# Start-up of the cross-attention pipeline: first-sequence weight preparation, constant and mask loads, and PE keep-awake work rescheduled across engines

A Trainium2 kernel in raw Bass, reviewed for correctness before it was run.

## The reference

~~~python
import numpy as np
import jax
import jax.numpy as jnp
def _softmax(x, axis=-1):
    return jax.nn.softmax(x, axis=axis)
def _gelu(x):
    return jax.nn.gelu(x, approximate=True)
def _silu(x):
    return jax.nn.silu(x)
def _sigmoid(x):
    return jax.nn.sigmoid(x)
def _layernorm(x, axis=-1, eps=1e-05):
    m = jnp.mean(x, axis=axis, keepdims=True)
    v = jnp.var(x, axis=axis, keepdims=True)
    return (x - m) / jnp.sqrt(v + eps)
def _scatter_add(tgt, idx, src, axis=0):
    return tgt.at[idx].add(src)
def _segment_sum(src, seg, n):
    return jax.ops.segment_sum(src, seg, n)
kernel_name = 'mk_xattn_seq_d1_seqx_r2_0bd140'
def setup_inputs(seed: int=0):
    np.random.seed(seed)
    _w = jnp.asarray
    def _rec_inputs():
        import jax
        import jax.numpy as jnp
        _rk = jax.random.key(seed)
        x = -0.0005207 + 1.001 * jax.random.normal(jax.random.fold_in(_rk, 1), (16, 512, 512), jnp.float32)
        _lenS = 512 - jax.random.randint(jax.random.fold_in(_rk, 7), (16,), 0, max(1, 512 // 4) + 1, jnp.int32)
        _lenS2 = 512 - jax.random.randint(jax.random.fold_in(_rk, 8), (16,), 0, max(1, 512 // 4) + 1, jnp.int32)
        _ctx_1024P = jax.random.normal(jax.random.fold_in(_rk, 11), (16, 16, 512), jnp.float32)
        _ctx_1024c = jax.random.dirichlet(jax.random.fold_in(_rk, 511), 0.3 * jnp.ones((16,), jnp.float32), (16, 512))
        _ctx_1024t = jnp.einsum('bsk,bkd->bsd', _ctx_1024c, _ctx_1024P)
        _ctx_1024t = _ctx_1024t * jax.lax.rsqrt(jnp.mean(jnp.square(_ctx_1024t)) + 1e-12) * 0.953939
        ctx_1024 = -1.39393e-06 + 0.999914 * (_ctx_1024t + 0.3 * jax.random.normal(jax.random.fold_in(_rk, 611), (16, 512, 512), jnp.float32))
        _validS = jnp.arange(512)[None, :] < _lenS[:, None]
        _validS2 = jnp.arange(512)[None, :] < _lenS2[:, None]
        _causal = jnp.tril(jnp.ones((512, 512), dtype=bool))
        mask_BxSxS2_ik1 = jnp.where(jnp.broadcast_to(_validS2[:, None, :], (16, 512, 512)), 1, 0).astype(jnp.int32)
        return (x, ctx_1024, mask_BxSxS2_ik1)
    x, ctx_1024, mask_BxSxS2_ik1 = _rec_inputs()
    def _L0_xattn_setup():
        import jax, jax.numpy as jnp
        import numpy as np
        H = 512
        NH = 16
        HD = H // NH
        EPS = 1e-05
        def _split_heads(x, B, L):
            return x.reshape(B, L, NH, HD).transpose(0, 2, 1, 3)
        key = jax.random.key(seed)
        ks = jax.random.split(key, 16)
        B, LQ, LK = (2, 512, 1024)
        s = 1.0 / np.sqrt(H)
        inp = {'query': jax.random.normal(ks[0], (B, LQ, H), jnp.float32), 'key': jax.random.normal(ks[1], (B, LK, H), jnp.float32), 'value': jax.random.normal(ks[2], (B, LK, H), jnp.float32), 'mask': jax.random.randint(ks[3], (B, LQ, LK), 0, 2, jnp.int32), 'Wq': jax.random.normal(ks[4], (H, H), jnp.float32) * s, 'bq': jnp.zeros((H,), jnp.float32), 'Wk': jax.random.normal(ks[5], (H, H), jnp.float32) * s, 'bk': jnp.zeros((H,), jnp.float32), 'Wv': jax.random.normal(ks[6], (H, H), jnp.float32) * s, 'bv': jnp.zeros((H,), jnp.float32), 'Wo': jax.random.normal(ks[7], (H, H), jnp.float32) * s, 'bo': jnp.zeros((H,), jnp.float32), 'ln_g': jnp.ones((H,), jnp.float32), 'ln_b': jnp.zeros((H,), jnp.float32)}
        return inp
    _L0_xattn_all = _L0_xattn_setup()
    _L0_xattn_in = {k: v for k, v in _L0_xattn_all.items() if k in ('Wq', 'bq', 'Wk', 'bk', 'Wv', 'bv', 'Wo', 'bo', 'ln_g', 'ln_b')}
    del _L0_xattn_all
    return {'x': x, 'ctx_1024': ctx_1024, 'mask_BxSxS2_ik1': mask_BxSxS2_ik1, 'L0_xattn_Wq': _L0_xattn_in['Wq'], 'L0_xattn_bq': _L0_xattn_in['bq'], 'L0_xattn_Wk': _L0_xattn_in['Wk'], 'L0_xattn_bk': _L0_xattn_in['bk'], 'L0_xattn_Wv': _L0_xattn_in['Wv'], 'L0_xattn_bv': _L0_xattn_in['bv'], 'L0_xattn_Wo': _L0_xattn_in['Wo'], 'L0_xattn_bo': _L0_xattn_in['bo'], 'L0_xattn_ln_g': _L0_xattn_in['ln_g'], 'L0_xattn_ln_b': _L0_xattn_in['ln_b']}
def reference(x, ctx_1024, mask_BxSxS2_ik1, L0_xattn_Wq, L0_xattn_bq, L0_xattn_Wk, L0_xattn_bk, L0_xattn_Wv, L0_xattn_bv, L0_xattn_Wo, L0_xattn_bo, L0_xattn_ln_g, L0_xattn_ln_b):
    import jax
    import jax.numpy as jnp
    def _L0_xattn_ref(query, key, value, mask, Wq, bq, Wk, bk, Wv, bv, Wo, bo, ln_g, ln_b):
        import jax, jax.numpy as jnp
        import numpy as np
        H = 512
        NH = 16
        HD = H // NH
        EPS = 1e-05
        def _split_heads(x, B, L):
            return x.reshape(B, L, NH, HD).transpose(0, 2, 1, 3)
        B, LQ, _ = query.shape
        LK = key.shape[1]
        Q = _split_heads(query @ Wq.T + bq, B, LQ)
        K = _split_heads(key @ Wk.T + bk, B, LK)
        V = _split_heads(value @ Wv.T + bv, B, LK)
        scores = jnp.einsum('bhqd,bhkd->bhqk', Q, K) / np.sqrt(HD)
        scores = jnp.where(mask[:, None, :, :] == 0, jnp.float32(-1000000000.0), scores)
        attn = jax.nn.softmax(scores, axis=-1)
        ctx = jnp.einsum('bhqk,bhkd->bhqd', attn, V)
        ctx = ctx.transpose(0, 2, 1, 3).reshape(B, LQ, H)
        out = ctx @ Wo.T + bo
        x = out + query
        mu = jnp.mean(x, axis=-1, keepdims=True)
        var = jnp.mean(jnp.square(x - mu), axis=-1, keepdims=True)
        return (x - mu) / jnp.sqrt(var + EPS) * ln_g + ln_b
    x = _L0_xattn_ref(x, ctx_1024, ctx_1024, mask_BxSxS2_ik1, L0_xattn_Wq, L0_xattn_bq, L0_xattn_Wk, L0_xattn_bk, L0_xattn_Wv, L0_xattn_bv, L0_xattn_Wo, L0_xattn_bo, L0_xattn_ln_g, L0_xattn_ln_b)
    return x
_drawn_inputs = setup_inputs
def setup_inputs(seed=0):
    import zlib
    import numpy as np
    out = dict(_drawn_inputs(seed))
    spreads = {'L0_xattn_bq': (0.0, 0.435),
     'L0_xattn_bk': (0.0, 0.8),
     'L0_xattn_bv': (0.0, 0.1),
     'L0_xattn_bo': (0.0, 0.1),
     'L0_xattn_ln_g': (1.0, 0.2),
     'L0_xattn_ln_b': (0.0, 0.1)}
    factors = {}
    for name, (base, spread) in spreads.items():
        noise = np.random.default_rng([zlib.crc32(name.encode()), seed]).standard_normal(out[name].shape)
        drawn = base * np.exp(spread * noise) if base else spread * noise
        out[name] = jnp.asarray(drawn.astype(out[name].dtype))
    for name, factor in factors.items():
        out[name] = (out[name] * factor).astype(out[name].dtype)
    return out
~~~

## The kernel before

This version passed the check below.

Parts that the change does not touch are left out, as marked.

~~~python
from contextlib import ExitStack
import concourse.bass as bass
from concourse import mybir
FP32 = mybir.dt.float32
FP32R = mybir.dt.float32r
BF16 = mybir.dt.bfloat16
INT32 = mybir.dt.int32
ALU = mybir.AluOpType
ACT = mybir.ActivationFunctionType
AX = mybir.AxisListType
NB = 16
L = 512
H = 512
P = 128
NH = 16
D = H // NH
HG = P // D
NG = NH // HG
NC = L // P
NK = H // P
EPS = 1e-5
SCALE = float(D) ** -0.5
MASKED = float(2 ** 60)
ROOT = float(2 ** 30)
LOWEST = -3.0e38
FULL = 16
UPS = NG * NC
UNITS = NB * UPS
GROUPS = NB * NG
LOOK = 6
START = -15
END = UNITS + 2
LAST = GROUPS - 1
SS, PS, CS, RAW, WS = 3, 3, 5, 7, 2
MADE = 4
KEPT = 4
STACKED = 3 * FULL
ROWS_IN = 2 * FULL
class Plan:
    SLOT = {0: ("K", 0, 3), 1: ("Q", 0, 3), 2: ("O", -1, 0), 3: ("O", -1, 1),
            4: ("O", -1, 2), 5: ("K", 1, 0), 6: ("Q", 1, 0), 7: ("O", -1, 3),
            8: ("K", 1, 1), 9: ("Q", 1, 1), 10: ("V", 1, 0), 11: ("K", 1, 2),
            12: ("Q", 1, 2), 13: ("V", 1, 1), 14: ("V", 1, 2), 15: ("V", 1, 3)}
    CASTS = {1: ((0, 0), (0, 1)), 2: ((0, 2), (0, 3)), 3: ((1, 0), (1, 1)), 4: ((1, 2), (1, 3))}
    SPLITS = {3: ((0, 0), (0, 1)), 4: ((0, 2), (0, 3), (1, 0), (1, 1)), 5: ((1, 2), (1, 3))}
    MASKS = {12: 0, 13: 1, 14: 2, 15: 3}
    INVERSE, NORMED, SCALED = (3, 5, 4, 5), (4, 8, 8, 6), (6, 9, 9, 9)
    def __init__(self):
        self.at, self.no, self.qk, self.v, self.o, self.unit = {}, {}, {}, {}, {}, {}
        self.qk_list = []
        for y in range(START, END):
            kind, seq, n = self.SLOT[y % UPS]
            seq += y // UPS
            if not 0 <= seq < NB:
                continue
            tile = (kind, seq, n)
            self.at[y], self.unit[tile] = tile, y
            self.no[tile] = len(self.no)
            if kind in "QK":
                self.qk[tile] = len(self.qk_list)
                self.qk_list.append(tile)
            else:
                kinds = self.v if kind == "V" else self.o
# ... lines 64 to 79 left out
    def stack_group(self, y):
        g, k = divmod(y + 8, NC)
        return g if k == 0 and 0 <= g < GROUPS else None
    def mask(self, y):
        s, kc = (y + 4) // UPS, self.MASKS.get(y % UPS)
        return ("M", s, kc) if kc is not None and 0 <= s < NB else None
# ... lines 86 to 100 left out
PLAN = Plan()
def cast_no(seq, use, t):
    return 2 * NK * seq + use * NK + t
def xattn_program(nc, x, xT, cT, mask, WqT, WkT, WvT, WoT, bq, bk, bv, bo, ln_g, ln_b, out):
    w_scratch = nc.dram_tensor("w_scratch", (2 * NG, P, 2, NK, P), FP32, kind="Internal").ap()
    stack_scratch = nc.dram_tensor("stack_scratch", (2, KEPT, 2, P, L), FP32, kind="Internal").ap()
    max_scratch = nc.dram_tensor("max_scratch", (2, HG, 2, HG, NC, D), FP32, kind="Internal").ap()
    with ExitStack() as ctx:
        def sb(name, shape, dt=FP32):
            return ctx.enter_context(nc.sbuf_tensor(name, shape, dt))
        def banks(name, n):
            return ctx.enter_context(nc.psum_tensor(name, [P, n, L], FP32))
# ... lines 113 to 147 left out
        def sem(name):
            return ctx.enter_context(nc.semaphore(name))
# ... lines 150 to 188 left out
        eps_added, rstd_ready = sem("eps_added"), sem("rstd_ready")
        shift_ready = sem("shift_ready")
        row_normed, row_scaled, row_done = sem("row_normed"), sem("row_scaled"), sem("row_done")
        def raw_no(seq, use, t):
            return 3 * NK * seq + use * NK + t
        def raw_wait(eng, seq, use, t):
            n = raw_no(seq, use, t)
            eng.wait_ge(raw_loaded[n % RAW], FULL * (n // RAW + 1))
        wk_raw = probs[:, 0].rearrange("p t (n c) -> p t n c", n=NG)
        wq_raw = probs[:, 1].rearrange("p t (n c) -> p t n c", n=NG)
        def by_tile(t):
            return t.rearrange("p n (t c) -> p t n c", t=NK).bitcast(FP32R)
        def last_bank(n):
            other = 1 - PLAN.ring["S", LAST] % 2
            return (proj_bank[:, 0], ring[:, other], exp_banks[:, 2], exp_banks[:, 3])[n]
        def bank(tile):
            return (ctx_bank if tile in PLAN.second_bank else proj_bank)[:, 0]
        block = ctx.enter_context(nc.Block())
        @block.sync
        def _(sp):
            def load_weight(w, dst, done):
                sp.dma_start(dst, w.rearrange("(t p) n -> p t n", p=P)).then_inc(done, FULL)
            def load_raw(seq, use, t):
                n = raw_no(seq, use, t)
                before = n - RAW
# ... lines 214 to 219 left out
                dst = raw[:, n % RAW] if use < 2 else raw[:, n % RAW].bitcast(INT32)
                sp.dma_start(dst, (cT, xT, mask)[use][seq, t * P:(t + 1) * P, :]).then_inc(
                    raw_loaded[n % RAW], FULL)
            def scratch(w, parts, split, done):
# ... lines 224 to 227 left out
            def load_weights(tile):
                i = PLAN.qk[tile]
                if i < MADE:
                    return
                sp.wait_ge(proj_done, PLAN.no[PLAN.qk_list[i - WS]] + 1)
                sp.wait_ge(wk_scratch if tile[0] == "K" else wq_scratch, 2 * FULL)
                w = (0 if tile[0] == "K" else NG) + tile[2]
                sp.dma_start(w_tile[:, i % WS].bitcast(FP32), w_scratch[w]).then_inc(
                    w_loaded[i % WS], FULL)
            def load_row(tile):
# ... lines 238 to 255 left out
            for dst, src in ((bk_s, bk), (bq_s, bq)):
                sp.dma_start(dst[:, :], src).then_inc(qk_bias_loaded, FULL)
            load_raw(0, 1, NK - 1)
            load_weight(WvT, probs[:, 2], wv_loaded)
# ... lines 260 to 271 left out
            def stack(kind, g):
                if g >= SS:
                    sp.wait_ge(scored, 2 * NC * (g - SS + 1))
                elif g == 2:
                    sp.wait_ge(wk_scratch, 2 * FULL)
                sp.wait_ge(halves_kept, 2 * FULL * (PLAN.qk[kind, g // NG, g % NG] + 1))
                dst, done = (q_stack, q_stacked) if kind == "Q" else (k_stack, k_stacked)
                kept = stack_scratch[0 if kind == "Q" else 1, g % KEPT]
                for part, src in enumerate((0, 1, 0) if kind == "Q" else (0, 0, 1)):
                    sp.dma_start(
                        dst[part * D:(part + 1) * D, g % SS * HG:(g % SS + 1) * HG, :].bitcast(FP32),
                        kept[src].rearrange("(h d) n -> d h n", d=D)).then_inc(done[g % SS], FULL)
            def turn_mask(s, kc):
                sp.wait_ge(bias_ready, (s + 1) * NC)
                if s >= 1:
# ... lines 287 to 295 left out
                if g >= SS:
                    sp.wait_ge(scored, 2 * NC * (g - SS + 1))
                sp.dma_start(max_scratch[g % 2].rearrange("b a h c i -> (b a h c) i"),
                             max_turns[:, :]).then_inc(max_stored, FULL)
                sp.wait_ge(max_stored, FULL * (g + 1))
                for part in range(2):
                    row = q_stack[3 * D + part:3 * D + part + 1, g % SS * HG:(g % SS + 1) * HG, :]
                    sp.dma_start(
                        row.bitcast(FP32).rearrange("p h (c b i) -> p (h c) b i", c=NC, b=HG),
                        max_scratch[g % 2, :, part:part + 1].rearrange("b a h c i -> a (h c) b i")
                    ).then_inc(max_loaded[g % SS], FULL)
            for y in range(START, END):
                if y == -8:
                    load_weight(WoT, wo[:, :, :], wo_loaded)
                    for dst, src in ((bv_s, bv), (bo_all, bo), (g_all, ln_g), (b_all, ln_b)):
                        sp.dma_start(dst[:, :], src).then_inc(consts_loaded, FULL)
                    scratch(0, (ctxT[:, 0:NG], q_stack[:, 2 * HG:3 * HG].bitcast(FP32)), wk_split,
                            wk_scratch)
                if PLAN.stack_group(y):
                    stack("K", PLAN.stack_group(y))
                    stack("Q", PLAN.stack_group(y))
                if PLAN.max_group(y) is not None:
                    move_maxes(PLAN.max_group(y))
                tile = PLAN.tile(y - 1)
                if tile and tile[0] in "QK":
                    keep_halves(tile)
                    if PLAN.qk[tile] < 2:
                        stack(tile[0], 0)
                if y == -7:
                    scratch(1, (total[:, :, :], rows[:, :, :]), wq_split, wq_scratch)
                tile = PLAN.tile(y + (1 if y < -4 else 2))
                if tile and tile[0] in "QK":
                    load_weights(tile)
                tile = PLAN.tile(y + 4)
                if tile and tile[0] == "O":
                    load_row(tile)
                seq, at = y // UPS + 1, y % UPS
                if at == 3 and 0 < seq < NB:
                    load_raw(seq, 1, 3)
                if at == 5 and 0 < seq < NB:
                    for t in range(3):
                        load_raw(seq, 2, t)
                if at == 6 and seq > 0:
                    if seq < NB:
                        load_raw(seq, 2, 3)
                    if seq + 1 < NB:
                        for t in range(3):
                            load_raw(seq + 1, 0, t)
                if at == 8 and 0 < seq and seq + 1 < NB:
                    load_raw(seq + 1, 0, 3)
                if y == -4:
                    for t in range(NK):
                        load_raw(1, 0, t)
                    for t in range(3):
                        load_raw(1, 1, t)
                if at == 11 and seq > 0 and seq + 1 < NB:
                    for t in range(3):
                        load_raw(seq + 1, 1, t)
                if PLAN.mask(y):
                    turn_mask(*PLAN.mask(y)[1:])
                for tile in PLAN.rows_due(y - 1, PLAN.SCALED):
                    store_row(tile)
                if y == UNITS - 2:
                    for n in range(NC - 1):
                        load_row(("O", NB - 1, n))
            load_row(("O", NB - 1, NC - 1))
            for n in range(NC):
                store_row(("O", NB - 1, n))
            for n in range(NC):
                sp.wait_ge(rows_stored[n], FULL * NB)
        @block.gpsimd
        def _(pool):
            nc.gpsimd.memset(eps_t[:, :], EPS).then_inc(consts_made, 1)
            nc.gpsimd.memset(half_t[:, :], -0.5).then_inc(consts_made, 1)
            nc.gpsimd.memset(ones[:, :], 1.0).then_inc(consts_made, 1)
            nc.gpsimd.memset(masked_t[:, :], MASKED).then_inc(consts_made, 1)
            def split_lo(seq, use, t):
                n = cast_no(seq, use, t)
                hi, lo = ((c_hi, c_lo), (x_hi, x_lo))[use]
                pool.wait_ge(hi_split, n + 1)
                nc.gpsimd.tensor_tensor(lo[:, t], raw[:, raw_no(seq, use, t) % RAW],
                                        hi[:, t].bitcast(FP32), ALU.subtract).then_inc(lo_split, 1)
            def add_probs(g, k):
                u = g * NC + k
                pool.wait_ge(exps, 2 * u + 2)
                if k == 1:
                    if g >= 1:
                        pool.wait_ge(ring_filled, PLAN.ring["S", g - 1] + 1)
                    else:
                        pool.wait_ge(wq_scratch, 2 * FULL)
                    first = probs[:, (u - 1) % PS]
                else:
                    pool.wait_ge(adds, 4 * g + 1)
                    first = total[:, :, :]
                nc.gpsimd.tensor_tensor(total[:, :, :], first, probs[:, u % PS],
                                        ALU.add).then_inc(adds, 1)
            def add_half(g, wave):
                u = g * NC + 3
                heads = slice(2 - 2 * wave, 4 - 2 * wave)
                pool.wait_ge(exps, 2 * u + wave + 1)
                pool.wait_ge(adds, 4 * g + 2)
                nc.gpsimd.tensor_tensor(total[:, heads], total[:, heads], probs[:, u % PS, heads],
                                        ALU.add).then_inc(adds, 1)
            def split_max(g):
                pool.wait_ge(ring_free, PLAN.ring["A", g, NC - 1, HG - 1] + 1)
                if g >= 1:
                    pool.wait_ge(max_turned, g)
                nc.gpsimd.tensor_copy(max_parts[:, 0], maxes[:, g % 2]).then_inc(max_rounded, 1)
                pool.wait_ge(max_rounded, g + 1)
                nc.gpsimd.tensor_tensor(max_parts[:, 1], maxes[:, g % 2],
                                        max_parts[:, 0].bitcast(FP32),
                                        ALU.subtract).then_inc(max_split, 1)
            def inverse_deviation(tile):
                n = PLAN.o[tile]
                at = slice(n % NC, n % NC + 1)
                pool.wait_ge(row_moments, n + 1)
                if n >= NC:
                    pool.wait_ge(row_normed, n - NC + 1)
                nc.gpsimd.tensor_tensor(rstd[:, at], moments[:, n % NC, 1:2], eps_t[:, :],
                                        ALU.add).then_inc(eps_added, 1)
                pool.wait_ge(eps_added, n + 1)
                nc.gpsimd.tensor_tensor(rstd[:, at], rstd[:, at], half_t[:, :],
                                        ALU.pow).then_inc(rstd_ready, 1)
                pool.wait_ge(rstd_ready, n + 1)
                nc.gpsimd.tensor_scalar(shift[:, at], moments[:, n % NC, 0:1], rstd[:, at], -1.0,
                                        ALU.mult, ALU.mult).then_inc(shift_ready, 1)
            def scale_row(tile):
                n = PLAN.o[tile]
                pool.wait_ge(row_normed, n + 1)
                if n == 0:
                    pool.wait_ge(consts_loaded, 4 * FULL)
                nc.gpsimd.tensor_tensor(rows[:, n % NC], rows[:, n % NC], g_all[:, :],
                                        ALU.mult).then_inc(row_scaled, 1)
                pool.wait_ge(row_scaled, n + 1)
                nc.gpsimd.tensor_tensor(rows[:, n % NC], rows[:, n % NC], b_all[:, :],
                                        ALU.add).then_inc(row_done, 1)
            def low_weights(src, hi, lo, done):
                pool.wait_ge(done, 1)
                nc.gpsimd.tensor_tensor(lo, src, hi.bitcast(FP32), ALU.subtract).then_inc(done, 1)
            for y in range(START, END):
                if y == -10:
                    low_weights(wk_raw, by_tile(ctxT[:, 0:NG]), by_tile(q_stack[:, 2 * HG:3 * HG]),
                                wk_split)
                    low_weights(wq_raw, by_tile(total[:, :, :]), by_tile(rows[:, :, :]), wq_split)
                if PLAN.max_group(y) is not None:
                    split_max(PLAN.max_group(y))
                for tile in PLAN.rows_due(y, PLAN.INVERSE):
                    inverse_deviation(tile)
                for cast in PLAN.casts(y, PLAN.SPLITS):
                    split_lo(*cast)
                g, k = divmod(y - 1, NC)
                if k in (1, 2) and 0 <= g < LAST:
                    add_probs(g, k)
                    if k == 2:
                        add_half(g, 0)
                        add_half(g, 1)
                for tile in PLAN.rows_due(y, PLAN.SCALED):
                    scale_row(tile)
            for n in range(NC):
                m = PLAN.o["O", NB - 1, n]
                pool.wait_ge(bo_ready, 1)
                pool.wait_ge(rows_loaded[n], FULL * (m // NC + 1))
                nc.gpsimd.tensor_tensor(rows[:, n], rows[:, n], bo_all[:, :],
                                        ALU.add).then_inc(tail_biased, 1)
            for n in range(NC):
                inverse_deviation(("O", NB - 1, n))
        @block.scalar
        def _(act):
            def seed(u, wave):
                s, kc = u // UPS, u % NC
                if u % UPS < NC:
                    act.wait_ge(mask_turned[kc], FULL * NC * (s + 1))
                if u >= 1:
                    act.wait_ge(exps, 2 * u - 1 + wave)
                else:
                    act.wait_ge(banks_written, 1)
                    act.wait_ge(bo_ready, 1)
                nc.scalar.activation(exp_banks[:, 2 - 2 * wave:4 - 2 * wave, :],
                                     biasT[:, kc:kc + 1, :].to_broadcast([P, 2, L]),
                                     ACT.Copy, scale=-1.0).then_inc(seeded, 1)
            def convert_mask(s, c):
                words = raw[:, raw_no(s, 2, c) % RAW]
                raw_wait(act, s, 2, c)
                nc.scalar.activation(words, words.bitcast(INT32), ACT.Square,
                                     scale=ROOT).then_inc(mask_scaled, 1)
                act.wait_ge(mask_scaled, s * NC + c + 1)
                if s >= 1:
                    act.wait_ge(ring_free, PLAN.ring["A", s * NG - 1, c, HG - 1] + 1)
                    act.wait_ge(mask_turned[NC - 1], FULL * NC * s)
                nc.scalar.activation(bias[:, c], words, ACT.Relu, bias=masked_t[:, 0:1],
                                     scale=-1.0).then_inc(bias_ready, 1)
            def exp(u, wave):
                act.wait_ge(scored, 2 * u + wave + 1)
                if u >= PS and wave == 0:
                    g, kc = divmod(u - PS, NC)
                    act.wait_ge(ctx_mm, u - PS + (2 if g == LAST else 1))
                    if g == LAST:
                        pass
                    elif kc == NC - 1:
                        act.wait_ge(adds, 4 * g + 4)
                    else:
                        act.wait_ge(adds, 4 * g + max(kc, 1))
                nc.scalar.activation(probs[:, u % PS, 2 - 2 * wave:4 - 2 * wave, :],
                                     exp_banks[:, 2 - 2 * wave:4 - 2 * wave, :],
                                     ACT.Exp).then_inc(exps, 1)
            def evacuate(tile):
                kind, seq, n = tile
                act.wait_ge(proj_done, PLAN.no[tile] + 1)
                if kind == "V":
                    m = seq * NC + n
                    if m >= 5:
                        s, kc = divmod(m - 5, NC)
                        act.wait_ge(ctx_mm, s * UPS + 3 * NC + kc + 1)
                    nc.scalar.copy(v[:, m % 5], bank(tile)).then_inc(v_out, 1)
                else:
                    b_ = bq_s if kind == "Q" else bk_s
                    i = PLAN.qk[tile]
                    if i:
                        act.wait_ge(halves_kept, 2 * FULL * i)
                    if i < 2:
                        act.wait_ge(*((bq_scaled, 1) if kind == "Q" else (qk_bias_loaded, 2 * FULL)))
                    nc.scalar.activation(qk_hi[:, :], bank(tile), ACT.Identity,
                                         bias=b_[:, n:n + 1]).then_inc(hi_out, 1)
            def normalise_row(tile):
                n = PLAN.o[tile]
                act.wait_ge(shift_ready, n + 1)
                nc.scalar.activation(rows[:, n % NC], rows[:, n % NC], ACT.Identity,
                                     bias=shift[:, n % NC:n % NC + 1],
                                     scale=rstd[:, n % NC:n % NC + 1]).then_inc(row_normed, 1)
            def cast(seq, use, t):
                raw_wait(act, seq, use, t)
                if seq:
                    act.wait_ge(proj_done, PLAN.no["KQ"[use], seq - 1, NG - 1] + 1)
                nc.scalar.copy((c_hi, x_hi)[use][:, t], raw[:, raw_no(seq, use, t) % RAW]
                               ).then_inc(hi_split, 1)
            act.wait_ge(consts_made, 4)
            nc.scalar.copy(warm[:, :], eps_t[:, :]).then_inc(table_loaded, 1)
            for y in range(START, END):
                for wave in range(2):
# ... lines 535 to 538 left out
                    tile = PLAN.tile(y - 1)
                    if wave == 0 and tile and tile[0] != "O":
                        evacuate(tile)
                if y == -10:
                    act.wait_ge(wk_loaded, FULL)
                    nc.scalar.copy(by_tile(ctxT[:, 0:NG]), wk_raw).then_inc(wk_split, 1)
                    act.wait_ge(wq_scaled, 1)
                    nc.scalar.copy(by_tile(total[:, :, :]), wq_raw).then_inc(wq_split, 1)
                for c in PLAN.casts(y, PLAN.CASTS):
                    cast(*c)
                for tile in PLAN.rows_due(y, PLAN.NORMED):
                    normalise_row(tile)
                s, c = divmod(y + 9, UPS)
                if c < NC and 0 <= s < NB:
                    convert_mask(s, c)
            for n in range(NC):
                normalise_row(("O", NB - 1, n))
        @block.vector
        def _(dve):
            def make_weights(tile):
                i = PLAN.qk[tile]
                src = (wq_raw if tile[0] == "Q" else wk_raw)[:, :, tile[2]]
                if i >= WS:
                    dve.wait_ge(proj_done, PLAN.no[PLAN.qk_list[i - WS]] + 1)
                nc.vector.tensor_copy(w_tile[:, i % WS, 0], src).then_inc(first_hi, 1)
                dve.wait_ge(first_hi, i + 1)
                nc.vector.tensor_tensor(w_tile[:, i % WS, 1], src,
                                        w_tile[:, i % WS, 0].bitcast(FP32),
                                        ALU.subtract).then_inc(first_lo, 1)
            def split(src, hi, lo, done):
                nc.vector.tensor_copy(hi, src).then_inc(done, 1)
                dve.wait_ge(done, 1)
                nc.vector.tensor_tensor(lo, src, hi.bitcast(FP32), ALU.subtract).then_inc(done, 1)
            nc.vector.memset(k_stack[3 * D:3 * D + 2, :, :].bitcast(FP32),
                             -1.0).then_inc(minus_ones, 1)
            dve.wait_ge(wk_loaded, FULL)
            make_weights(("K", 0, 0))
            dve.wait_ge(qk_bias_loaded, 2 * FULL)
            nc.vector.tensor_scalar(bq_s[:, :], bq_s[:, :], SCALE, None,
                                    ALU.mult).then_inc(bq_scaled, 1)
            dve.wait_ge(wq_loaded, FULL)
            nc.vector.tensor_scalar(probs[:, 1], probs[:, 1], SCALE, None,
                                    ALU.mult).then_inc(wq_scaled, 1)
            dve.wait_ge(wq_scaled, 1)
            make_weights(("Q", 0, 0))
            def prologue(y):
                if y == -9:
                    make_weights(("K", 0, 1))
                if y == -8:
                    make_weights(("Q", 0, 1))
                    dve.wait_ge(wv_loaded, FULL)
                    split(probs[:, 2], wv_hi[:, :, :], wv_lo[:, :, :], wv_split)
                if y == -6:
                    dve.wait_ge(consts_loaded, 4 * FULL)
                    nc.vector.tensor_copy(recipT[:, :, :], bv_s[:, :].unsqueeze(2).to_broadcast(
                        [P, NG, P])).then_inc(bv_wide, 1)
                if y == -3:
                    dve.wait_ge(bv_wo, 1)
                    nc.vector.tensor_tensor(bo_all[:, :], exp_banks[:, 0], bo_all[:, :],
                                            ALU.add).then_inc(bo_ready, 1)
            def row_max(y, h):
                item = PLAN.score(y, h)
                if not item:
                    return
                _, g, c, _ = item
                n = PLAN.ring[item]
                dve.wait_ge(ring_filled, n + 1)
                if g % NG == 0:
                    dve.wait_ge(bias_ready, g // NG * NC + c + 1)
                if g >= 2 and c == 0 and h == 0:
                    dve.wait_ge(max_split, g - 1)
                nc.vector.tensor_tensor_reduce(
                    out=ring[:, n % 2], in0=ring[:, n % 2], in1=bias[:, c], scale=1.0,
                    scalar=LOWEST, op0=ALU.subtract, op1=ALU.max,
# ... lines 613 to 619 left out
            def bias_output(tile):
                m = PLAN.o[tile]
                dve.wait_ge(proj_done, PLAN.no[tile] + 1)
                nc.vector.tensor_tensor(proj_bank[:, 0], proj_bank[:, 0], bo_all[:, :],
                                        ALU.add).then_inc(o_biased, 1)
            def finish_tile(tile):
# ... lines 626 to 632 left out
                elif kind != "V":
                    dve.wait_ge(hi_out, PLAN.qk[tile] + 1)
                    nc.vector.scalar_tensor_tensor(
                        out=qk_lo[:, :], in0=bank(tile),
                        scalar=(bq_s if kind == "Q" else bk_s)[:, n:n + 1],
                        in1=qk_hi[:, :].bitcast(FP32), op0=ALU.add,
                        op1=ALU.subtract).then_inc(lo_out, 1)
            def turn_sums(g):
                n = PLAN.ring["S", g]
# ... lines 642 to 657 left out
            def normalise_ctx(g):
# ... lines 659 to 661 left out
                if g >= CS:
                    dve.wait_ge(proj_done, PLAN.no["O", (g - CS) // NG, NC - 1] + 1)
                nc.vector.tensor_tensor(ctxT[:, g % CS], ctx_bank[:, 0],
                                        recipT[:, :, :].rearrange("p a q -> p (a q)"),
                                        ALU.mult).then_inc(normed, 1)
            def row_statistics(tile):
                n = PLAN.o[tile]
                dve.wait_ge(o_out, n + 1)
                nc.vector.bn_stats(stats[:, n % NC], rows[:, n % NC]).then_inc(row_stats, 1)
            def row_aggregate(tile):
                n = PLAN.o[tile]
                dve.wait_ge(row_stats, n + 1)
                if n >= NC:
                    dve.wait_ge(shift_ready, n - NC + 1)
                nc.vector.bn_aggr(moments[:, n % NC], stats[:, n % NC]).then_inc(row_moments, 1)
            for y in range(START, END):
                prologue(y)
# ... lines 679 to 682 left out
                tile = PLAN.tile(y - 1)
# ... lines 684 to 700 left out
                tile = PLAN.tile(y - 2)
# ... lines 702 to 711 left out
            def scale_last(n):
                m = PLAN.o["O", NB - 1, n]
                dve.wait_ge(row_normed, m + 1)
                nc.vector.tensor_tensor(rows[:, n], rows[:, n], g_all[:, :],
                                        ALU.mult).then_inc(row_scaled, 1)
                dve.wait_ge(row_scaled, m + 1)
                nc.vector.tensor_tensor(rows[:, n], rows[:, n], b_all[:, :],
# ... lines 719 to 722 left out
                    scale_last(n - 1)
            scale_last(NC - 1)
        @block.tensor
        def _(pe):
            pe.wait_ge(consts_made, 4)
            def keep_awake(count):
                pe.wait_ge(hi_split, 1)
                for b in range(count):
                    mm = nc.tensor.matmul(exp_banks[:, 1 + b % 3], c_hi[:, 0, 0:P], c_hi[:, 0],
                                          start=True, stop=True)
                return mm
            def prologue(y):
                if -12 <= y <= -7:
                    mm = keep_awake(9 if y == -12 else 6)
                    if y == -7:
                        mm.then_inc(banks_written, 1)
                if y == -5:
                    pe.wait_ge(wo_loaded, FULL)
                    pe.wait_ge(bv_wide, 1)
                    for t in range(NK):
                        mm = nc.tensor.matmul(exp_banks[:, 0], recipT[:, t], wo[:, t], start=t == 0,
                                              stop=t == NK - 1)
                    mm.then_inc(bv_wo, 1)
            def score(y, h):
                item = PLAN.score(y, h)
                if not item:
                    return
                _, g, c, _ = item
                n = PLAN.ring[item]
# ... lines 752 to 757 left out
                nc.tensor.matmul(ring[:, n % 2], q_stack[0:3 * D, at, c * P:(c + 1) * P],
                                 k_stack[0:3 * D, at, :], start=True,
                                 stop=True).then_inc(ring_filled, 1)
            def shifted_scores(u, wave):
                if not 0 <= u < UNITS:
                    return
                g, kc = divmod(u, NC)
                if kc == 0 and wave == 0:
                    pe.wait_ge(max_loaded[g % SS], ROWS_IN * (g // SS + 1))
                    if g == 0:
                        pe.wait_ge(minus_ones, 1)
                pe.wait_ge(seeded, 2 * u + wave + 1)
                for h in (2 - 2 * wave, 3 - 2 * wave):
                    at = g % SS * HG + h
                    mm = nc.tensor.matmul(exp_banks[:, h],
                                          k_stack[0:3 * D + 2, at, kc * P:(kc + 1) * P],
                                          q_stack[0:3 * D + 2, at, :], start=False, stop=True,
                                          skip_group_check=True)
                mm.then_inc(scored, 1)
            def context(u):
                g, kc = divmod(u, NC)
# ... lines 779 to 784 left out
                for h in range(HG):
                    col = (g % NG * HG + h) * D
                    mm = nc.tensor.matmul(ctx_bank[h * D:(h + 1) * D, 0], v[:, m % 5, col:col + D],
                                          probs[:, u % PS, h], start=kc == 0, stop=kc == NC - 1)
                mm.then_inc(ctx_mm, 1)
            def sum_last(u):
                n = PLAN.ring["S", LAST]
# ... lines 792 to 797 left out
                if u % NC == NC - 1:
                    mm.then_inc(ring_filled, 1)
            def sum_probs(g):
                n = PLAN.ring["S", g]
                pe.wait_ge(adds, 4 * g + 4)
                pe.wait_ge(ring_free, n - 1)
                for h in range(HG):
                    mm = nc.tensor.matmul(ring[h * D:(h + 1) * D, n % 2], ones[:, :], total[:, h],
                                          start=True, stop=True)
                mm.then_inc(ring_filled, 1)
            def projection(tile, half):
                kind, seq, n = tile
                cols = slice(n * P, (n + 1) * P)
                if half == 0:
                    b = PLAN.before(tile)
                    if b:
                        if b[0] in "QK":
                            pe.wait_ge(lo_out, PLAN.qk[b] + 1)
                        else:
                            pe.wait_ge(v_out if b[0] == "V" else o_out,
                                       (PLAN.v if b[0] == "V" else PLAN.o)[b] + 1)
                    if kind in "QK":
                        i = PLAN.qk[tile]
                        if i < MADE:
                            pe.wait_ge(first_lo, i + 1)
                        else:
                            pe.wait_ge(w_loaded[i % WS], FULL * ((i - MADE) // WS + 1))
                    if kind == "O":
                        pe.wait_ge(normed, (seq + 1) * NG)
                    elif kind == "V" and seq == 0:
                        pe.wait_ge(wv_split, 2)
# ... lines 829 to 851 left out
                if half:
                    mm.then_inc(proj_done, 1)
            def i_of(tile):
                return PLAN.qk[tile] % WS
            def last_output(n, t):
# ... lines 857 to 862 left out
                    pe.wait_ge(exps, 2 * UNITS)
                if n == 0 and t == NK - 1:
                    pe.wait_ge(normed, GROUPS)
                mm = nc.tensor.matmul(last_bank(n), ctxT[:, (GROUPS - NG + t) % CS,
                                                         n * P:(n + 1) * P],
                                      wo[:, t], start=t == 0, stop=t == NK - 1)
                if t == NK - 1:
                    mm.then_inc(tail_done, 1)
            for y in range(START, END):
                prologue(y)
                if y < 0 and PLAN.tile(y - 1):
                    projection(PLAN.tile(y - 1), 1)
                shifted_scores(y, 0)
                score(y, 0)
                score(y, 1)
                if y >= 0 and PLAN.tile(y - 1):
                    projection(PLAN.tile(y - 1), 1)
                shifted_scores(y, 1)
                score(y, 2)
                score(y, 3)
                if 0 <= y - 1 < UNITS:
                    context(y - 1)
                if PLAN.sums(y) and PLAN.sums(y)[1] < LAST:
                    sum_probs(PLAN.sums(y)[1])
                if y - 1 in range(UNITS - NC, UNITS):
                    sum_last(y - 1)
                if PLAN.tile(y):
                    projection(PLAN.tile(y), 0)
# ... lines 891 to 900 left out
def kernel(x, ctx_1024, mask_BxSxS2_ik1, L0_xattn_Wq, L0_xattn_bq, L0_xattn_Wk, L0_xattn_bk,
# ... lines 902 to 928 left out
    aps = [nc.dram_tensor(n, t.shape, mybir.dt.from_np(t.dtype), kind="ExternalInput").ap()
           for n, t in ins.items()]
    aps.append(nc.dram_tensor("out_dram", (NB, L, H), FP32, kind="ExternalOutput").ap())
# ... lines 932 to 935 left out
~~~

## The change

The change shortens the ramp before the first attention unit. All eight Q/K weight tiles of sequence 0 are now split into high and low parts on chip, four by the Vector engine and four by GpSimd, so none of them has to come back from the DRAM scratch. The output-projection weights, the constants, the scratch stores and the next sequence's raw loads move later, and the mask turns move ahead of the maxima. Keep-awake matmuls are spread by a small table, and the first seed waits only for the banks that it writes.

~~~diff
--- before.py
+++ after.py
@@ -31,9 +31,10 @@
 START = -15
 END = UNITS + 2
 LAST = GROUPS - 1
 SS, PS, CS, RAW, WS = 3, 3, 5, 7, 2
-MADE = 4
+MADE = 2 * NG
+AWAKE = {-12: 9, -10: 4, -9: 4, -8: 4, -7: 3, -6: 6}
 KEPT = 4
 STACKED = 3 * FULL
 ROWS_IN = 2 * FULL
 class Plan:
@@ -43,8 +44,9 @@
             12: ("Q", 1, 2), 13: ("V", 1, 1), 14: ("V", 1, 2), 15: ("V", 1, 3)}
     CASTS = {1: ((0, 0), (0, 1)), 2: ((0, 2), (0, 3)), 3: ((1, 0), (1, 1)), 4: ((1, 2), (1, 3))}
     SPLITS = {3: ((0, 0), (0, 1)), 4: ((0, 2), (0, 3), (1, 0), (1, 1)), 5: ((1, 2), (1, 3))}
     MASKS = {12: 0, 13: 1, 14: 2, 15: 3}
+    MAKE = {-6: ("K", 0, 2), -5: ("Q", 0, 2), -3: ("K", 0, 3), -2: ("Q", 0, 3)}
     INVERSE, NORMED, SCALED = (3, 5, 4, 5), (4, 8, 8, 6), (6, 9, 9, 9)
     def __init__(self):
         self.at, self.no, self.qk, self.v, self.o, self.unit = {}, {}, {}, {}, {}, {}
         self.qk_list = []
@@ -197,8 +199,17 @@
         wk_raw = probs[:, 0].rearrange("p t (n c) -> p t n c", n=NG)
         wq_raw = probs[:, 1].rearrange("p t (n c) -> p t n c", n=NG)
         def by_tile(t):
             return t.rearrange("p n (t c) -> p t n c", t=NK).bitcast(FP32R)
+        def make_weights(eng, ops, tile):
+            i = PLAN.qk[tile]
+            src = (wq_raw if tile[0] == "Q" else wk_raw)[:, :, tile[2]]
+            if i >= WS:
+                eng.wait_ge(proj_done, PLAN.no[PLAN.qk_list[i - WS]] + 1)
+            ops.tensor_copy(w_tile[:, i % WS, 0], src).then_inc(first_hi, 1)
+            eng.wait_ge(first_hi, i + 1)
+            ops.tensor_tensor(w_tile[:, i % WS, 1], src, w_tile[:, i % WS, 0].bitcast(FP32),
+                              ALU.subtract).then_inc(first_lo, 1)
         def last_bank(n):
             other = 1 - PLAN.ring["S", LAST] % 2
             return (proj_bank[:, 0], ring[:, other], exp_banks[:, 2], exp_banks[:, 3])[n]
         def bank(tile):
@@ -304,27 +315,29 @@
                         row.bitcast(FP32).rearrange("p h (c b i) -> p (h c) b i", c=NC, b=HG),
                         max_scratch[g % 2, :, part:part + 1].rearrange("b a h c i -> a (h c) b i")
                     ).then_inc(max_loaded[g % SS], FULL)
             for y in range(START, END):
-                if y == -8:
+                if y == -5:
                     load_weight(WoT, wo[:, :, :], wo_loaded)
                     for dst, src in ((bv_s, bv), (bo_all, bo), (g_all, ln_g), (b_all, ln_b)):
                         sp.dma_start(dst[:, :], src).then_inc(consts_loaded, FULL)
                     scratch(0, (ctxT[:, 0:NG], q_stack[:, 2 * HG:3 * HG].bitcast(FP32)), wk_split,
                             wk_scratch)
                 if PLAN.stack_group(y):
                     stack("K", PLAN.stack_group(y))
                     stack("Q", PLAN.stack_group(y))
+                if PLAN.mask(y):
+                    turn_mask(*PLAN.mask(y)[1:])
                 if PLAN.max_group(y) is not None:
                     move_maxes(PLAN.max_group(y))
                 tile = PLAN.tile(y - 1)
                 if tile and tile[0] in "QK":
                     keep_halves(tile)
                     if PLAN.qk[tile] < 2:
                         stack(tile[0], 0)
-                if y == -7:
+                if y == -1:
                     scratch(1, (total[:, :, :], rows[:, :, :]), wq_split, wq_scratch)
-                tile = PLAN.tile(y + (1 if y < -4 else 2))
+                tile = PLAN.tile(y + 2)
                 if tile and tile[0] in "QK":
                     load_weights(tile)
                 tile = PLAN.tile(y + 4)
                 if tile and tile[0] == "O":
@@ -342,18 +355,17 @@
                         for t in range(3):
                             load_raw(seq + 1, 0, t)
                 if at == 8 and 0 < seq and seq + 1 < NB:
                     load_raw(seq + 1, 0, 3)
-                if y == -4:
+                if y == -1:
                     for t in range(NK):
                         load_raw(1, 0, t)
+                if y == 0:
                     for t in range(3):
                         load_raw(1, 1, t)
                 if at == 11 and seq > 0 and seq + 1 < NB:
                     for t in range(3):
                         load_raw(seq + 1, 1, t)
-                if PLAN.mask(y):
-                    turn_mask(*PLAN.mask(y)[1:])
                 for tile in PLAN.rows_due(y - 1, PLAN.SCALED):
                     store_row(tile)
                 if y == UNITS - 2:
                     for n in range(NC - 1):
@@ -432,12 +444,14 @@
             def low_weights(src, hi, lo, done):
                 pool.wait_ge(done, 1)
                 nc.gpsimd.tensor_tensor(lo, src, hi.bitcast(FP32), ALU.subtract).then_inc(done, 1)
             for y in range(START, END):
-                if y == -10:
+                if y == -9:
                     low_weights(wk_raw, by_tile(ctxT[:, 0:NG]), by_tile(q_stack[:, 2 * HG:3 * HG]),
                                 wk_split)
                     low_weights(wq_raw, by_tile(total[:, :, :]), by_tile(rows[:, :, :]), wq_split)
+                if y in PLAN.MAKE:
+                    make_weights(pool, nc.gpsimd, PLAN.MAKE[y])
                 if PLAN.max_group(y) is not None:
                     split_max(PLAN.max_group(y))
                 for tile in PLAN.rows_due(y, PLAN.INVERSE):
                     inverse_deviation(tile)
@@ -467,10 +481,9 @@
                     act.wait_ge(mask_turned[kc], FULL * NC * (s + 1))
                 if u >= 1:
                     act.wait_ge(exps, 2 * u - 1 + wave)
                 else:
-                    act.wait_ge(banks_written, 1)
-                    act.wait_ge(bo_ready, 1)
+                    act.wait_ge(*((bo_ready, 1) if wave else (banks_written, 1)))
                 nc.scalar.activation(exp_banks[:, 2 - 2 * wave:4 - 2 * wave, :],
                                      biasT[:, kc:kc + 1, :].to_broadcast([P, 2, L]),
                                      ACT.Copy, scale=-1.0).then_inc(seeded, 1)
             def convert_mask(s, c):
@@ -554,46 +567,36 @@
             for n in range(NC):
                 normalise_row(("O", NB - 1, n))
         @block.vector
         def _(dve):
-            def make_weights(tile):
-                i = PLAN.qk[tile]
-                src = (wq_raw if tile[0] == "Q" else wk_raw)[:, :, tile[2]]
-                if i >= WS:
-                    dve.wait_ge(proj_done, PLAN.no[PLAN.qk_list[i - WS]] + 1)
-                nc.vector.tensor_copy(w_tile[:, i % WS, 0], src).then_inc(first_hi, 1)
-                dve.wait_ge(first_hi, i + 1)
-                nc.vector.tensor_tensor(w_tile[:, i % WS, 1], src,
-                                        w_tile[:, i % WS, 0].bitcast(FP32),
-                                        ALU.subtract).then_inc(first_lo, 1)
             def split(src, hi, lo, done):
                 nc.vector.tensor_copy(hi, src).then_inc(done, 1)
                 dve.wait_ge(done, 1)
                 nc.vector.tensor_tensor(lo, src, hi.bitcast(FP32), ALU.subtract).then_inc(done, 1)
             nc.vector.memset(k_stack[3 * D:3 * D + 2, :, :].bitcast(FP32),
                              -1.0).then_inc(minus_ones, 1)
             dve.wait_ge(wk_loaded, FULL)
-            make_weights(("K", 0, 0))
-            dve.wait_ge(qk_bias_loaded, 2 * FULL)
-            nc.vector.tensor_scalar(bq_s[:, :], bq_s[:, :], SCALE, None,
-                                    ALU.mult).then_inc(bq_scaled, 1)
+            make_weights(dve, nc.vector, ("K", 0, 0))
             dve.wait_ge(wq_loaded, FULL)
             nc.vector.tensor_scalar(probs[:, 1], probs[:, 1], SCALE, None,
                                     ALU.mult).then_inc(wq_scaled, 1)
             dve.wait_ge(wq_scaled, 1)
-            make_weights(("Q", 0, 0))
+            make_weights(dve, nc.vector, ("Q", 0, 0))
+            dve.wait_ge(qk_bias_loaded, 2 * FULL)
+            nc.vector.tensor_scalar(bq_s[:, :], bq_s[:, :], SCALE, None,
+                                    ALU.mult).then_inc(bq_scaled, 1)
             def prologue(y):
                 if y == -9:
-                    make_weights(("K", 0, 1))
+                    make_weights(dve, nc.vector, ("K", 0, 1))
                 if y == -8:
-                    make_weights(("Q", 0, 1))
+                    make_weights(dve, nc.vector, ("Q", 0, 1))
                     dve.wait_ge(wv_loaded, FULL)
                     split(probs[:, 2], wv_hi[:, :, :], wv_lo[:, :, :], wv_split)
-                if y == -6:
+                if y == -3:
                     dve.wait_ge(consts_loaded, 4 * FULL)
                     nc.vector.tensor_copy(recipT[:, :, :], bv_s[:, :].unsqueeze(2).to_broadcast(
                         [P, NG, P])).then_inc(bv_wide, 1)
-                if y == -3:
+                if y == -1:
                     dve.wait_ge(bv_wo, 1)
                     nc.vector.tensor_tensor(bo_all[:, :], exp_banks[:, 0], bo_all[:, :],
                                             ALU.add).then_inc(bo_ready, 1)
             def row_max(y, h):
@@ -731,13 +734,9 @@
                     mm = nc.tensor.matmul(exp_banks[:, 1 + b % 3], c_hi[:, 0, 0:P], c_hi[:, 0],
                                           start=True, stop=True)
                 return mm
             def prologue(y):
-                if -12 <= y <= -7:
-                    mm = keep_awake(9 if y == -12 else 6)
-                    if y == -7:
-                        mm.then_inc(banks_written, 1)
-                if y == -5:
+                if y == -2:
                     pe.wait_ge(wo_loaded, FULL)
                     pe.wait_ge(bv_wide, 1)
                     for t in range(NK):
                         mm = nc.tensor.matmul(exp_banks[:, 0], recipT[:, t], wo[:, t], start=t == 0,
@@ -871,8 +870,12 @@
             for y in range(START, END):
                 prologue(y)
                 if y < 0 and PLAN.tile(y - 1):
                     projection(PLAN.tile(y - 1), 1)
+                if y in AWAKE:
+                    mm = keep_awake(AWAKE[y])
+                    if y == max(AWAKE):
+                        mm.then_inc(banks_written, 1)
                 shifted_scores(y, 0)
                 score(y, 0)
                 score(y, 1)
                 if y >= 0 and PLAN.tile(y - 1):
~~~

## The check

The check is the build for the chip, then a run in the instruction-level simulator with its race detector on. The run must end, and the outputs must be finite and agree with the reference within bounds. The ways it can end:

A. it passes
B. a data race: two accesses to the same memory (SBUF, PSUM or DRAM) that nothing orders, a PSUM bank conflict among them
C. a semaphore race: a wait that different increments can meet, or an increment or clear that is not ordered with a wait and can change what the wait sees
D. deadlock or hang: instructions wait on each other for ever, whether the build finds the cycle, the simulator stops, or the run times out
E. NaN or inf turns up in an output or on the way
F. wrong values: finite, but they differ from the reference by more than the check allows
G. a read of memory that was never written or still holds another tile's data, or an access out of bounds
H. the build refuses the kernel: no space, an operand or instruction that the hardware rules do not allow, or a check of the builder such as low-precision accumulation
I. the chip stops the program with an error

## The review, before the run

**Numbering.** From `SLOT`, the tiles of sequence 0 sit at K0 −11, Q0 −10, K1 −8, Q1 −7, V0 −6, K2 −5, Q2 −4, V1–V3 −3 to −1, K3 0, Q3 1. Their `PLAN.qk` numbers are K0 0, Q0 1, K1 2, Q1 3, K2 4, Q2 5, K3 6, Q3 7. Their `PLAN.no` numbers are K0 0, Q0 1, K1 2, Q1 3, V0 4, K2 5, Q2 6, K3 10, Q3 11.

**Weight slots, data.** GpSimd makes i=4..7 after `eng.wait_ge(proj_done, PLAN.no[PLAN.qk_list[i - WS]] + 1)`, that is 3, 4, 6 and 7. Those are reached in PE units −7, −6, −4 and −3, one unit before each `MAKE` entry. Each slot of `w_tile` is free by then, and no wait cycle arises.

**Semaphores `first_hi` and `first_lo`: least trust.** Until now the Vector engine alone incremented both, so program order fixed which increment gave which value. Now it gives counts 1–4 and GpSimd gives 5–8.
- The hand-over is i=3 (Q1, Vector) to i=4 (K2, GpSimd). The Vector engine starts Q1 after `proj_done >= 2`. GpSimd starts K2 after `proj_done >= 3`, which means that K1 is projected.
- K1's projection needs `first_lo >= 3` and the release of an earlier bank. Nothing visible in it needs Q1's weights. PE asks for `first_lo >= 4` only in `projection(Q1, 0)`, after K1's `proj_done`.
- GpSimd's earlier waits (`wk_split`, `wq_split`, `hi_split`) do not cover Q1 either.
- So GpSimd's `tensor_copy` increment of `first_hi` is not ordered with the Vector engine's fourth. The Vector wait `first_hi >= 4` can be met by K2's increment in place of its own copy.
- GpSimd's later wait for `first_hi >= 5` proves that Q1's high part exists, but not its low part. PE's `first_lo >= 4` can then be met by 0, 1, 2 and K2's increment while Q1's subtract is unfinished.
- By likely timing the Vector engine wins easily: two 512-element operations against a whole projection. A detector that works from ordering does not accept timing. A wait by GpSimd on `first_lo >= 4` before its first copy would close this.

**Raw weights in `probs`.** `exp(0)` and `exp(1)` overwrite `wk_raw` and `wq_raw`. GpSimd reads them last at −3 and −2, and `make_weights` stands before `split_max` in its loop. With `split_max(0)` at −2 the chain is `max_split`, turned maxima, `max_loaded`, `scored`, exp. `max_group` is hidden, so some doubt stays.

**Scratch sources.**
- `total` is guarded by `pool.wait_ge(wq_scratch, 2 * FULL)`.
- The third `q_stack` slot is guarded by the `wk_scratch` wait in `stack` at g=2.
- That same wait reaches PE before `ctx_mm` 4, so `ctxT` is safe.
- `rows` follows SP's `wq_scratch` wait in `load_weights` for sequence 1, ahead of the first row load.

**`w_loaded`.** The first loaded tile is i=8, with `(i - MADE) // WS + 1` = 1 on slot 0. `MADE` is even, so the parity holds.

**PSUM seeding.** `seed(0,0)` writes banks 2 and 3 after `banks_written`, from PE unit −6. `seed(0,1)` writes banks 0 and 1 after `bo_ready`, and ACT order carries the first wait to bank 1. The six last keep-awake matmuls set the written bits of banks 1–3, and the bias product sets those of bank 0.

**Deadlock.**
- Vector −3, PE −2, Vector −1 and `seed(0,1)` form a forward chain.
- `turn_mask(0,0)` at SP −4 needs masks converted by ACT −6.
- In later sequences, turning masks before `keep_halves` waits only on older work.
- Raw loads 12–18 keep their ring order.

**Other.** `bq_scaled` still precedes Q0's evacuation. GpSimd already rounds to float32r in `split_max`, so the operand types are accepted. The arithmetic is unchanged.

A 0.19, B 0.08, C 0.64, D 0.04, E 0.01, F 0.01, G 0.01, H 0.01, I 0.01
Forecast: C

## The result

The version failed with a semaphore race.

~~~text
SemaphoreRace: Pool (I-3183) increments semaphore 109:first_hi from 4 to 5 and is not ordered after DVE (I-9377)'s wait for it >= 4, which can be met by DVE (I-9375) (incremented it to 4) and also by this update: on hardware the wait may pass after either.
~~~

## The repair

A later version passed the same check. Against the failing version:

~~~diff
--- before.py
+++ after.py
@@ -199,18 +199,20 @@
         wk_raw = probs[:, 0].rearrange("p t (n c) -> p t n c", n=NG)
         wq_raw = probs[:, 1].rearrange("p t (n c) -> p t n c", n=NG)
         def by_tile(t):
             return t.rearrange("p n (t c) -> p t n c", t=NK).bitcast(FP32R)
         def make_weights(eng, ops, tile):
             i = PLAN.qk[tile]
             src = (wq_raw if tile[0] == "Q" else wk_raw)[:, :, tile[2]]
             if i >= WS:
                 eng.wait_ge(proj_done, PLAN.no[PLAN.qk_list[i - WS]] + 1)
+            if i:
+                eng.wait_ge(first_lo, i)
             ops.tensor_copy(w_tile[:, i % WS, 0], src).then_inc(first_hi, 1)
             eng.wait_ge(first_hi, i + 1)
             ops.tensor_tensor(w_tile[:, i % WS, 1], src, w_tile[:, i % WS, 0].bitcast(FP32),
                               ALU.subtract).then_inc(first_lo, 1)
         def last_bank(n):
             other = 1 - PLAN.ring["S", LAST] % 2
             return (proj_bank[:, 0], ring[:, other], exp_banks[:, 2], exp_banks[:, 3])[n]
         def bank(tile):
             return (ctx_bank if tile in PLAN.second_bank else proj_bank)[:, 0]
~~~

## Why

The fault is in `make_weights(eng, ops, tile)` once two engines call it. It raises `first_hi` with `ops.tensor_copy(w_tile[:, i % WS, 0], src).then_inc(first_hi, 1)`, waits with `eng.wait_ge(first_hi, i + 1)`, and raises `first_lo` after the subtract. The wait names a count, not a copy. While the Vector engine made every tile, its program order tied count `i + 1` to tile `i`.

The change sets `MADE = 2 * NG`, which is 8, and adds `MAKE`, so GpSimd makes tiles 4 to 7. By `SLOT` the Q/K tiles of sequence 0 are numbered K0 0, Q0 1, K1 2, Q1 3, K2 4, Q2 5, K3 6, Q3 7. The Vector engine's fourth increment belongs to Q1, and GpSimd's first to K2.

The only wait in K2's call before its increment is `eng.wait_ge(proj_done, PLAN.no[PLAN.qk_list[i - WS]] + 1)`. With `i - WS` = 2 this is K1, so the count is 3. K1's projection needs `first_lo` at 3, and PE asks for `first_lo` at 4 only in the later `projection` of Q1. So `proj_done >= 3` says that K1's slot, which K2 takes over, is free to write, but not that Q1 has been made.

The order that the tool objects to is this:
- `first_hi` stands at 3 after K1's copy.
- The Vector engine issues Q1's copy and waits for 4.
- GpSimd passes `proj_done >= 3`, finishes K2's copy and increments.
- The wait for 4 passes on K2's increment, and Q1's subtract may read a high part that is not yet written.

In the simulated run the increments came in the intended order, as the message shows: DVE took the count to 4 and Pool from 4 to 5. The checker objects because nothing orders Pool's increment after DVE's wait.

The repair adds one wait before the copy:

`if i:` / `eng.wait_ge(first_lo, i)`

Tile `i` may not touch `first_hi` until the subtract of tile `i - 1` has completed. That subtract follows its own wait on `first_hi >= i`. For K2, `first_lo >= 4` places Pool's increment after DVE's wait for 4. Each count can then be reached by one increment only, so this is a cure and does not merely silence the check.

The same line covers `first_lo`. Without it, K0, Q0, K1 and K2 could bring that count to 4 and release PE's wait for Q1 early. The message names only `first_hi`. Whether the checker would have reported `first_lo` as well is not settled.

At the hand-over, `i` = 4, the new wait does the cross-engine work. Among tiles 1 to 3 and 5 to 7 one engine's program order already fixes the sequence. A wait placed only before K2's copy should be enough, not run.

The repair touches nothing else. The later loads and scratch stores, the moved `turn_mask`, the `AWAKE` table, the split seed wait and the moved bias scaling are all in the version that passed, so none of them brings on this failure by itself.

## On a chip

It could do harm: an early pass leaves Q1's subtract without a wait on the copy before it, and the Trainium skill, page "VectorE: DVE Perf Modes", states that the pipeline drain does not make a same-engine read after write safe. Slot 1 could then still hold part of Q0's high weights, and Q1's low part would come out wrong; by the code alone, PE could also start on Q1 before its low part is written. GpSimd must first overtake the Vector engine by about a whole projection, and no chip run is shown.

## The review in hindsight

The review named the fault and its letter. The deciding step was to ask what K2's own wait proves: "GpSimd starts K2 after `proj_done >= 3`, which means that K1 is projected", followed by "Nothing visible in it needs Q1's weights". With counts 1–4 given to the Vector engine and 5–8 to GpSimd, that gave the pair the tool reports: the wait for 4 and the increment from 4 to 5.

It also kept timing apart from order. It judged that the Vector engine "wins easily" and still held that a detector does not accept timing; the message bears this out, since the increments did come in the intended order. Its proposed closure, a GpSimd wait on `first_lo >= 4` before the first copy, is what the repair's line amounts to at the hand-over. The early release of PE through `first_lo`, which it also described, is not reported by the tool but is closed by the same line.

## What to carry to other kernels

When work that used one engine is shared between two, look at every counting semaphore that the moved code increments. A wait for `i + 1` stands for item `i` while something orders the increments, and program order stops doing so at the hand-over. Where the waits on that semaphore are `wait_ge`, as here, find, before the second engine's first increment, the wait which proves that the first engine's last increment of that semaphore has landed; a wait that only frees the buffer does not prove it. A run in which the increments arrive in the right order is no evidence that they must.
